# A change to a kernel

A Trainium2 kernel in raw Bass. Each change is traced through the code before it is run; then its result is given, and at the end why.

## The inputs

From the reference program:

~~~python
kernel_name = 'mk_seq_postln_d4_jaxref_r8_5e3ff8'
~~~

The reference program's inputs, by name, type and shape:

~~~text
L0_attn_hidden_states: float32 [1, 1024, 512]
L0_attn_up_w: float32 [128, 512]
L0_attn_gate_w: float32 [128, 512]
L0_attn_local_point: float32 [128]
L0_attn_local_approx_output: float32 [512, 128]
L0_attn_fuse_weight: float32 [512, 128, 6]
L0_attn_discount_factor: float32 [6]
L0_attn_ffn_gate_w: float32 [1248, 512]
L0_attn_ffn_up_w: float32 [1248, 512]
L0_attn_ffn_down_w: float32 [512, 1248]
L0_ffn_W_org: float32 [512, 512]
L0_ffn_lora_down: float32 [8, 512, 64]
L0_ffn_lora_up: float32 [8, 64, 512]
L0_ffn_lora_keys: float32 [8, 128]
L0_ffn_Wq: float32 [128, 512]
L1_attn_weight_qkv: float32 [6144, 512]
L1_attn_weight_proj: float32 [512, 4096]
L1_ffn_gate_w: int32 [512, 1792]
L1_ffn_gate_z: int32 [4, 1792]
L1_ffn_gate_s: float32 [4, 1792]
L1_ffn_up_w: int32 [512, 1792]
L1_ffn_up_z: int32 [4, 1792]
L1_ffn_up_s: float32 [4, 1792]
L1_ffn_down_w: int32 [1792, 512]
L1_ffn_down_z: int32 [14, 512]
L1_ffn_down_s: float32 [14, 512]
L2_attn_Win: float32 [64, 512]
L2_attn_bin: float32 [64]
L2_attn_ln1_w: float32 [4, 64]
L2_attn_ln1_b: float32 [4, 64]
L2_attn_phz_re: float32 [4, 64]
L2_attn_phz_im: float32 [4, 64]
L2_attn_lc_re: float32 [4, 64]
L2_attn_lc_im: float32 [4, 64]
L2_attn_sc_lin: float32 [4, 64]
L2_attn_ln2_w: float32 [4, 64]
L2_attn_ln2_b: float32 [4, 64]
L2_attn_W1: float32 [4, 256, 64]
L2_attn_b1: float32 [4, 256]
L2_attn_W2: float32 [4, 64, 256]
L2_attn_b2: float32 [4, 64]
L2_attn_lnl_w: float32 [64]
L2_attn_lnl_b: float32 [64]
L2_attn_Wout: float32 [512, 64]
L2_attn_bout: float32 [512]
L2_ffn_W_base: float32 [512, 512]
L2_ffn_b_base: float32 [512]
L2_ffn_A: float32 [64, 512]
L2_ffn_B: float32 [512, 64]
L2_ffn_WL: float32 [64, 512]
L2_ffn_WR: float32 [512, 64]
L3_attn_wq_w: float32 [512, 512]
L3_attn_wq_b: float32 [512]
L3_attn_wk_w: float32 [16, 512]
L3_attn_wk_b: float32 [16]
L3_attn_wv_w: float32 [16, 512]
L3_attn_wv_b: float32 [16]
L3_attn_wo_w: float32 [512, 512]
L3_attn_wo_b: float32 [512]
L3_ffn_w_gate: int32 [1376, 512]
L3_ffn_w_up: int32 [1376, 512]
L3_ffn_w_down: int32 [512, 1376]
L3_ffn_scale_gate: float32 []
L3_ffn_scale_up: float32 []
L3_ffn_scale_down: float32 []
~~~

## The kernel

This version passes the check below. Parts that the changes do not touch are left out, as marked.

~~~python
from contextlib import ExitStack
import numpy as np
import concourse.bass as bass
from concourse import mybir
F32 = mybir.dt.float32
F32R = mybir.dt.float32r
BF16 = mybir.dt.bfloat16
I32 = mybir.dt.int32
ALU = mybir.AluOpType
ACT = mybir.ActivationFunctionType
AX = mybir.AxisListType
P = 128
TOK = 1024
DIM = 512
NT = TOK // P
KC = DIM // P
HALF = 512
# ... lines 18 to 20 left out
class Chip:
    def __init__(self, nc, ctx):
        self.nc, self.ctx = nc, ctx
        self.x_tok = self.sb("x_tok", [P, NT, DIM], F32)
        self.x_feat = self.sb("x_feat", [P, KC, TOK], F32)
# ... lines 26 to 34 left out
        self.ffn_base["loaded"] = [0, 0]
# ... lines 36 to 38 left out
    def sb(self, name, shape, dt, ctx=None):
        return (ctx or self.ctx).enter_context(self.nc.sbuf_tensor(name, shape, dt))
    def sem(self, name):
        return self.ctx.enter_context(self.nc.semaphore(name))
class Tail:
    NAMES = ("out_ready", "out_taken", "ln_step", "var_ready", "std_ready", "normed", "transposed", "feat_ready")
    def __init__(self, chip, out_bank, tr_bank, last=False):
        self.c, self.out_bank, self.tr_bank, self.last = chip, out_bank, tr_bank, last
# ... lines 47 to 50 left out
    def dve(self, dve, t, bias=None):
        c, nc = self.c, self.c.nc
        row = c.x_tok[:, t, :]
        def step(ins):
            c.ln_count += 1
            ins.then_inc(self.ln_step, 1)
            dve.wait_ge(self.ln_step, c.ln_count)
        dve.wait_ge(self.out_ready, self.base + t + 1)
        if bias is None:
            nc.vector.tensor_tensor(row, row, self.out_bank[t % 2][:, :], ALU.add).then_inc(self.out_taken, 1)
            dve.wait_ge(self.out_taken, self.base + t + 1)
        else:
            nc.vector.tensor_tensor(row, row, self.out_bank[t % 2][:, :], ALU.add).then_inc(self.out_taken, 1)
            dve.wait_ge(self.out_taken, self.base + t + 1)
            step(nc.vector.tensor_tensor(row, row, bias[:, :], ALU.add))
        step(nc.vector.bn_stats(c.stats[:, t, :], row))
        nc.vector.bn_aggr(c.mean_var[:, t, :], c.stats[:, t, :]).then_inc(self.var_ready, 1)
        dve.wait_ge(self.std_ready, self.base + t + 1)
        step(nc.vector.reciprocal(c.rstd[:, t:t + 1], c.std[:, t:t + 1]))
        nc.vector.tensor_scalar(row, row, c.mean_var[:, t, 0:1], c.rstd[:, t:t + 1],
                                ALU.subtract, ALU.mult).then_inc(self.normed, 1)
    def act_std(self, act, t):
        c, nc = self.c, self.c.nc
        act.wait_ge(self.var_ready, self.base + t + 1)
        nc.scalar.activation(c.std[:, t:t + 1], c.mean_var[:, t, 1:2], ACT.Sqrt,
                             bias=c.eps[:, 0:1]).then_inc(self.std_ready, 1)
    def act_copy(self, act, t):
        c, nc = self.c, self.c.nc
        act.wait_ge(self.transposed, self.base + t + 1)
        src = self.tr_bank[t % 2][:, :].rearrange("p (k n) -> p k n", k=KC)
        nc.scalar.copy(c.x_feat[:, :, t * P:(t + 1) * P], src).then_inc(self.feat_ready, 1)
# ... lines 82 to 89 left out
    def pe(self, pe, t):
# ... lines 91 to 96 left out
        for k in range(KC):
            ins = nc.tensor.transpose(self.tr_bank[t % 2][:, k * P:(k + 1) * P],
# ... lines 99 to 123 left out
class FfnFront:
    UP = 2 * KC * P
    def __init__(self, c, name, weights, zeros=None, scales=None, scale=None, down_too=True):
# ... lines 127 to 129 left out
        self.width = self.UP + (DIM if down_too else 0)
        self.stage = c.sb(f"{name}_stage", [P, 2, self.width], F32, self.scope)
        self.raw = self.stage.bitcast(I32) if down_too else self.stage
        self.loaded = c.ffn_loaded
# ... lines 134 to 140 left out
    def load_tile(self, sp, f, slot):
        sp.dma_start(self.raw[:, slot, :], self.weights[f]).then_inc(self.loaded[slot], 16)
    def load_zeros_scales(self, sp, f):
        sp.dma_start(self.z_int[:, :], self.zeros[f].partition_broadcast(P)).then_inc(self.zs_loaded, 16)
        sp.dma_start(self.s_all[:, :], self.scales[f].partition_broadcast(P)).then_inc(self.zs_loaded, 16)
    def load_first(self, sp):
# ... lines 147 to 149 left out
        if self.scale is not None:
            for i, one in enumerate(self.scale):
                sp.dma_start(self.sc[:, i:i + 1], one.partition_broadcast(P)).then_inc(self.scale_loaded, 16)
        self.load_tile(sp, 1, 1)
def swiglu(c, front, down=None, last=None,
# ... lines 155 to 161 left out
    with ExitStack() as own:
        def sb(n, shape, dt, scope=own):
            return c.sb(f"{name}_{n}", shape, dt, scope)
        def sem(n):
            return c.sem(f"{name}_{n}")
        stage, w_int = front.stage, front.raw
        with ExitStack() as up_stage:
            x = sb("x", [P, 2, KC, TOK], F32R, up_stage)
            w_up = sb("w_up", [P, 2, 2, up_width], F32R, up_stage)
            gate = sb("gate", [P, HALF], F32, up_stage)
# ... lines 172 to 176 left out
        wd = sb("wd", [P, 2, tiles, DIM], F32R)
        part_h = sb("part_h", [P, 2, 2, per, P], F32R)
        up_size = (2 * KC * TOK + 4 * up_width + HALF + (2 if zeros is None else 4) * width + 3)
        down_size = 2 * tiles * DIM + 4 * per * P
        sb("above_both", [P, max(8, up_size - down_size + 64)], F32)
        w_down = sb("w_down", [P, tiles, DIM], F32)
        hidden = sb("hidden", [P, tiles, TOK], F32)
        g_bank, u_bank = c.bank[0:2], c.bank[2:4]
        tail = Tail(c, c.bank[4:6], c.bank[6:8], last is not None)
# ... lines 186 to 188 left out
        loaded = c.ffn_loaded
# ... lines 190 to 195 left out
        def split_h(engine, t, g, part):
            src = hidden[:, groups[g].start:groups[g].stop, t * P:(t + 1) * P]
            n, u = len(groups[g]), 2 * t + g
            if part == 0:
# ... lines 200 to 203 left out
                nc.scalar.copy(part_h[:, g, 0, 0:n, :], src).then_inc(h_hi, 1)
            else:
                engine.wait_ge(h_hi, base["h_hi"] + u + 1)
                nc.vector.tensor_tensor(part_h[:, g, 1, 0:n, :], src, part_h[:, g, 0, 0:n, :].bitcast(F32),
# ... lines 208 to 216 left out
        with nc.Block() as block:
# ... lines 218 to 240 left out
            def _(pe):
                if extra_pe is not None:
                    extra_pe[0](pe)
                def gate_and_up(f, slot, first):
                    pe.wait_ge(w_lo, base["w_lo"] + f + 1)
                    for half in range(2):
# ... lines 247 to 250 left out
                        for which, bank, done in ((0, g_bank, gate_done), (1, u_bank, up_done)):
                            for k in range(KC):
                                at = (which * KC + k) * P
                                for n, (w_part, x_part) in enumerate(PASSES):
                                    ins = nc.tensor.matmul(bank[half][:, :], w_up[:, slot, w_part, at:at + P],
                                                           x[:, x_part, k, half * HALF:(half + 1) * HALF],
# ... lines 257 to 280 left out
            def _(act):
                for half in range(2):
                    cols = slice(half * HALF, (half + 1) * HALF)
                    if x_loaded is not None:
                        act.wait_ge(x_loaded[half], 16)
                    nc.scalar.copy(x[:, 0, :, cols], c.x_feat[:, :, cols]).then_inc(x_hi, 1)
                def split_w_up(f, slot, first):
                    if quantised:
                        act.wait_ge(dequantised, base["dequantised"] + f + 1)
                    else:
                        act.wait_ge(loaded[slot], base["loaded"][slot] + 8 * (f - slot) + 16)
# ... lines 292 to 294 left out
                def silu(f, fresh=False):
                    for half in range(2):
# ... lines 297 to 299 left out
                        nc.scalar.activation(gate[:, :], g_bank[half][:, :], ACT.Silu).then_inc(gated, 1)
# ... lines 301 to 329 left out
            def _(dve):
                if scale is not None:
                    dve.wait_ge(scale_loaded, 16 * len(scale))
                def split_w_up(f, slot, first):
                    if zeros is not None:
                        dve.wait_ge(loaded[slot], base["loaded"][slot] + 8 * (f - slot) + 16)
# ... lines 336 to 343 left out
                    elif quantised:
                        dve.wait_ge(loaded[slot], base["loaded"][slot] + 8 * (f - slot) + 16)
# ... lines 346 to 354 left out
                def multiply(f):
                    for half in range(2):
                        dve.wait_ge(gated, base["gated"] + 2 * f + half + 1)
                        dve.wait_ge(up_done, base["up_done"] + 2 * f + half + 1)
                        nc.vector.tensor_tensor(hidden[:, f, half * HALF:(half + 1) * HALF], gate[:, :],
# ... lines 360 to 364 left out
                for half in range(2):
                    dve.wait_ge(x_hi, base["x_hi"] + half + 1)
                    cols = slice(half * HALF, (half + 1) * HALF)
                    nc.vector.tensor_tensor(x[:, 1, :, cols], c.x_feat[:, :, cols], x[:, 0, :, cols].bitcast(F32),
# ... lines 369 to 390 left out
    for slot in range(2):
        base["loaded"][slot] += 16 * len(range(slot, tiles, 2))
def gradient_ffn(c, a):
    nc = c.nc
    G, GRAD_ORDER_MIN, THD = 6, 4, 2.5
    with ExitStack() as own:
        def sb(n, shape):
            return c.sb(f"series_{n}", shape, F32, own)
        with ExitStack() as before_terms:
            w_proj = c.sb("series_w_proj", [P, 2, KC, P], F32, before_terms)
        terms = sb("terms", [P, G + 1, TOK])
        w_fuse = sb("w_fuse", [P, G + 1, DIM])
        delta, keep = sb("delta", [P, TOK]), sb("keep", [P, TOK])
# ... lines 404 to 410 left out
        def stream(sp):
            sp.dma_start(w_proj[:, :, :, :], a["L0_proj"]).then_inc(proj_loaded, 16)
            for half in range(2):
                cols = slice(half * HALF, (half + 1) * HALF)
                sp.dma_start(c.x_feat[:, :, cols], a["x_feat"].rearrange("(k p) n -> p k n", p=P)[:, :, cols])\
                    .then_inc(x_loaded[half], 16)
        def loads(sp):
            sp.dma_start(point[:, :], a["L0_point"]).then_inc(small_loaded, 16)
            sp.dma_start(disc[:, :], a["L0_disc"].partition_broadcast(P)).then_inc(small_loaded, 16)
            sp.dma_start(w_fuse[:, :, :], a["L0_fuse"]).then_inc(fuse_loaded, 16)
            sp.dma_start(c.x_tok[:, :, :], a["x_tok"].rearrange("(t p) n -> p t n", p=P)).then_inc(tok_loaded, 16)
        def project(pe):
            pe.wait_ge(proj_loaded, 16)
            for half in range(2):
                pe.wait_ge(x_loaded[half], 16)
                for which in range(2):
                    for k in range(KC):
                        ins = nc.tensor.matmul(c.bank[4 + 2 * which + half][:, :], w_proj[:, which, k, :],
                                               c.x_feat[:, k, half * HALF:(half + 1) * HALF],
# ... lines 430 to 441 left out
        def make_terms(dve):
# ... lines 443 to 452 left out
            for half in range(2):
                cols = slice(half * HALF, (half + 1) * HALF)
                nc.vector.tensor_copy(terms[:, 0, cols], c.bank[4 + half][:, :])
                then(nc.vector.tensor_scalar(delta[:, cols], c.bank[6 + half][:, :], point[:, 0:1], None,
# ... lines 457 to 470 left out
def product_tiles(c, pe, tail, w, t, chunks=KC):
# ... lines 472 to 474 left out
    for k in range(chunks):
        ins = nc.tensor.matmul(tail.out_bank[t % 2][:, :], c.x_feat[:, k, t * P:(t + 1) * P], w[:, k, :],
                               start=k == 0, stop=k == chunks - 1)
    ins.then_inc(tail.out_ready, 1)
def lora_then_single_key(c, a, load_ahead):
# ... lines 480 to 483 left out
    with ExitStack() as own:
        def sb(n, shape):
            return c.sb(f"lora_{n}", shape, F32, own)
        def sem(n):
            return c.sem(f"lora_{n}")
        w_org, w_eff = sb("w_org", [P, KC, DIM]), sb("w_eff", [P, KC, DIM])
        down, up, up_c = sb("down", [P, RC, DIM]), sb("up", [P, RC, DIM]), sb("up_c", [P, RC, DIM])
# ... lines 491 to 495 left out
        wv, wo = sb("wv", [P, KV, DIM]), sb("wo", [P, SLOTS, PER, DIM])
        pair, wo_sum, w_values = sb("pair", [P, 2, DIM]), sb("wo_sum", [P, KV, DIM]), sb("w_values", [P, KC, DIM])
        tail = Tail(c, c.bank[4:6], c.bank[6:8])
# ... lines 499 to 505 left out
        with nc.Block() as block:
# ... lines 507 to 566 left out
            def _(act):
                act.wait_ge(top_ready, 1)
                nc.scalar.activation(e[:, :], c.bank[1][:, 0:E], ACT.Exp, bias=neg[:, 0:1], scale=K ** -0.5)\
# ... lines 570 to 574 left out
            def _(dve):
# ... lines 576 to 582 left out
                nc.vector.tensor_scalar(mean[:, :], mean[:, :], 1.0 / TOK, None, ALU.mult).then_inc(mean_ready, 1)
# ... lines 584 to 621 left out
class TwoLorasWeights:
    def __init__(self, c, own):
        self.base, self.bias = c.sb("two_base", [P, KC, DIM], F32, own), c.sb("two_bias", [P, DIM], F32, own)
        self.low, self.high = c.sb("two_low", [64, 2, DIM], F32, own), c.sb("two_high", [64, 2, DIM], F32, own)
        self.loaded, self.base_loaded = c.sem("two_loaded"), c.sem("two_base_loaded")
    def load(self, sp, a):
        sp.dma_start(self.low[:, :, :], a["L2_low"]).then_inc(self.loaded, 16)
        sp.dma_start(self.high[:, :, :], a["L2_high"]).then_inc(self.loaded, 16)
        sp.dma_start(self.base[:, :, :], a["L2_base"]).then_inc(self.base_loaded, 16)
        sp.dma_start(self.bias[:, :], a["L2_bias"].partition_broadcast(P)).then_inc(self.base_loaded, 16)
def two_loras(c, weights):
    nc = c.nc
    R, SCALING = 64, 16 / 64
    with ExitStack() as own:
        def sb(n, shape):
            return c.sb(f"two_{n}", shape, F32, own)
        def sem(n):
            return c.sem(f"two_{n}")
        base, bias, low, high = weights.base, weights.bias, weights.low, weights.high
        w_eff = sb("w_eff", [P, KC, DIM])
        low_sum, high_sum = sb("low_sum", [R, DIM]), sb("high_sum", [R, DIM])
        tail = Tail(c, c.bank[4:6], c.bank[6:8])
        loaded, base_loaded = weights.loaded, weights.base_loaded
        summed, delta_ready, eff_ready = sem("summed"), sem("delta"), sem("eff")
        with nc.Block() as block:
# ... lines 647 to 662 left out
            def _(dve):
                dve.wait_ge(loaded, 32)
# ... lines 665 to 671 left out
                for t in range(NT):
                    tail.dve(dve, t, bias)
C_DIM, C_DEPTH, C_FF = 64, 4, 256
class Rotation:
    LEVELS = 10
    def __init__(self, c):
        self.c = c
        self.wave = c.sb("wave", [P, C_DEPTH, TOK], F32)
        self.decay = c.sb("decay", [P, C_DEPTH], F32)
        self.start = c.sb("scan_start", [P, C_DEPTH], F32)
        self.half_ready = c.sem("rot_done")
    def scratch(self, own):
        c = self.c
        self.other = c.sb("rot_other", [P, C_DEPTH, TOK // 2], F32, own)
        self.tmp = c.sb("rot_tmp", [P, C_DEPTH, TOK // 2], F32, own)
        self.par = c.sb("rot_par", [P, 4, C_DEPTH], F32, own)
        self.turn = c.sb("rot_turn", [P, self.LEVELS, 2, C_DEPTH], F32, own)
        self.small = c.sb("rot_small", [P, 8, C_DEPTH], F32, own)
        self.sign = c.sb("rot_sign", [P, 1], F32, own)
        self.loaded, self.step = c.sem("rot_loaded"), c.sem("rot_step")
# ... lines 692 to 694 left out
    def load(self, sp, a):
        sp.dma_start(self.par[:, :, :], a["L2_par"]).then_inc(self.loaded, 16)
# ... lines 697 to 702 left out
    def dve(self, dve):
        nc, small, par = self.c.nc, self.small, self.par
        count = 0
        def then(ins):
            nonlocal count
            count += 1
            ins.then_inc(self.turn_step, 1)
            dve.wait_ge(self.turn_step, count)
        tt, ts, stt = nc.vector.tensor_tensor, nc.vector.tensor_scalar, nc.vector.scalar_tensor_tensor
        big, zero, re, im, size, root, length = (small[:, i, :] for i in range(7))
        dve.wait_ge(self.loaded, 16)
        then(stt(re, par[:, 0, :], -1.0, par[:, 0, :], ALU.mult, ALU.max))
        then(stt(im, par[:, 1, :], -1.0, par[:, 1, :], ALU.mult, ALU.max))
        then(tt(big, re, im, ALU.max))
        then(ts(zero, big, 0.0, None, ALU.is_equal))
        then(tt(length, big, zero, ALU.add))
        then(nc.vector.reciprocal(size, length))
        then(tt(re, par[:, 0, :], size, ALU.mult))
        then(tt(im, par[:, 1, :], size, ALU.mult))
        then(tt(re, re, zero, ALU.add))
        then(tt(size, re, re, ALU.mult))
        then(tt(root, im, im, ALU.mult))
        tt(size, size, root, ALU.add).then_inc(self.size_ready, 1)
        dve.wait_ge(self.root_ready, 1)
        then(tt(length, big, root, ALU.mult))
        nc.vector.tensor_copy(length, length).then_inc(self.size_ready, 1)
        then(nc.vector.reciprocal(size, root))
        then(tt(re, re, size, ALU.mult))
        then(tt(im, im, size, ALU.mult))
        then(tt(size, re, re, ALU.mult))
        then(tt(root, im, im, ALU.mult))
        then(tt(size, size, root, ALU.add))
        then(ts(size, size, -0.5, 1.5, ALU.mult, ALU.add))
        turn = self.turn
        then(tt(turn[:, 0, 0, :], re, size, ALU.mult))
        then(tt(turn[:, 0, 1, :], im, size, ALU.mult))
        for n in range(1, self.LEVELS):
            cos, sin = turn[:, n - 1, 0, :], turn[:, n - 1, 1, :]
            then(tt(re, cos, cos, ALU.mult))
            then(tt(im, sin, sin, ALU.mult))
            then(tt(turn[:, n, 0, :], re, im, ALU.subtract))
            then(stt(turn[:, n, 1, :], cos, 2.0, sin, ALU.mult, ALU.mult))
        nc.vector.tensor_copy(re, re).then_inc(self.turns_ready, 1)
    def pool(self, pool):
# ... lines 747 to 754 left out
        for half, (re, im, sign) in enumerate(((1.0, 0.0, 1.0), (0.0, 1.0, -1.0))):
            rows = slice(half * C_DIM, (half + 1) * C_DIM)
            nc.gpsimd.memset(wave[rows, :, 0:1], re)
            nc.gpsimd.memset(other[rows, :, 0:1], im)
            then(nc.gpsimd.memset(self.sign[rows, :], sign))
        pool.wait_ge(self.turns_ready, 1)
        for level in range(self.LEVELS):
            n = 1 << level
            cos, sin = (self.turn[:, level, i, :].unsqueeze(2).to_broadcast([P, C_DEPTH, n]) for i in range(2))
            src, dst = slice(0, n), slice(n, 2 * n)
            then(mul(tmp[:, :, src], other[:, :, src], sin, ALU.mult))
            then(mul(wave[:, :, dst], wave[:, :, src], cos, ALU.mult))
            then(mul(wave[:, :, dst], wave[:, :, dst], tmp[:, :, src], ALU.subtract))
            if level < self.LEVELS - 1:
                then(mul(tmp[:, :, src], wave[:, :, src], sin, ALU.mult))
                then(mul(other[:, :, dst], other[:, :, src], cos, ALU.mult))
                then(mul(other[:, :, dst], other[:, :, dst], tmp[:, :, src], ALU.add))
        pool.wait_ge(self.loaded, 16)
        then(mul(tmp[:, :, 0], self.par[:, 2, :], wave[:, :, 1], ALU.mult))
        then(mul(tmp[:, :, 1], self.par[:, 3, :], other[:, :, 1], ALU.mult))
        then(mul(tmp[:, :, 0], tmp[:, :, 0], tmp[:, :, 1], ALU.subtract))
        nc.gpsimd.tensor_scalar(self.start[:, :], tmp[:, :, 0], self.sign[:, 0:1], None, ALU.mult)\
            .then_inc(self.half_ready, 1)
def conv_stack(c, a, load_ahead):
# ... lines 779 to 795 stand in the diff
        twice = sb("twice", [P, NT, 2, LOW])
# ... lines 797 to 837 stand in the diff
                ins.then_inc(const, 1)
                def root(n):
                    for half in range(2):
                        tiles = slice(half * HT, (half + 1) * HT)
                        pool.wait_ge(var_ready, 2 * n + half + 1)
                        nc.gpsimd.tensor_tensor(rstd[:, tiles], var[:, tiles], power[:, tiles], ALU.pow)\
                            .then_inc(rstd_ready, 1)
                def prepare(i, first):
                    if not first:
                        pool.wait_ge(ff_ready, 4 * i)
                    nc.gpsimd.tensor_copy(w1[:, :], w1_all[:, i, :]).then_inc(w1_ready, 1)
                    if not first:
                        pool.wait_ge(hidden_ready, 4 * i)
                    nc.gpsimd.tensor_copy(col[:, :], cols[:, i, :]).then_inc(col_ready, 1)
                    root(2 * i)
                    root(2 * i + 1)
                prepare(0, True)
                with pool.Fori(1, C_DEPTH) as i:
                    prepare(i, False)
# ... lines 857 to 863 stand in the diff
                                               c.x_feat[:, k, t * P:(t + 1) * P], w_in[:, k, :],
                                               start=k == 0, stop=k == KC - 1)
                ins.then_inc(h_in, 1)
                def transposes(n):
                    for half in range(2):
                        pe.wait_ge(normed, 2 * n + half + 1)
                        for t in range(NT // 2):
                            ins = nc.tensor.transpose(tr_bank[half][:, t * P:(t + 1) * P],
                                                      twice[:, half * NT // 2 + t, :, :]
                                                      .rearrange("p a d -> p (a d)"), c.ident[:, :])
                        ins.then_inc(turned_up, 1)
                def layer(i):
                    transposes(2 * i)
                    for half in range(2):
                        pe.wait_ge(back_ready, 2 * i + half + 1)
                        for t in range(half * NT // 2, (half + 1) * NT // 2):
                            ins = nc.tensor.matmul(half_bank[half][:, t % HT * LOW:(t % HT + 1) * LOW],
                                                   back[:, t * P:(t + 1) * P], fold_sc[:, i, :],
                                                   start=True, stop=True)
                        ins.then_inc(conv_ready, 1)
                    transposes(2 * i + 1)
                    pe.wait_ge(w1_ready, i + 1)
                    for half in range(2):
                        pe.wait_ge(n2_ready, 2 * i + half + 1)
                        for f in range(FT):
                            nc.tensor.matmul(ff_bank[2 * half + f][:, :], w1[:, f * P:(f + 1) * P],
                                             normed2[:, half * HALF:(half + 1) * HALF],
                                             start=True, stop=True).then_inc(ff_ready, 1)
                    for half in range(2):
                        pe.wait_ge(hidden_ready, 4 * i + 2 * half + 2)
                        for t in range(half * NT // 2, (half + 1) * NT // 2):
                            for f in range(FT):
                                ins = nc.tensor.matmul(half_bank[half][:, t % HT * LOW:(t % HT + 1) * LOW],
# ... lines 897 to 903 stand in the diff
                pe.wait_ge(n2_ready, 2 * C_DEPTH + 2)
                for t in range(NT):
                    if t >= 2:
                        pe.wait_ge(tail.out_taken, tail.base + t - 1)
                    nc.tensor.matmul(tail.out_bank[t % 2][:, :], normed2[:, t * P:(t + 1) * P], w_out[:, :],
                                     start=True, stop=True).then_inc(tail.out_ready, 1)
                    if t:
                        tail.pe(pe, t - 1)
                tail.pe(pe, NT - 1)
            @block.scalar
            def _(act):
                act.wait_ge(loaded, LOADS)
# ... lines 916 to 922 stand in the diff
                    for half in range(2):
                        act.wait_ge(turned_up, 4 * i + half + 1)
                        nc.scalar.activation(y[:, half * HALF:(half + 1) * HALF], tr_bank[half][:, :], ACT.Silu,
                                             scale=col[:, 0:1], bias=col[:, 1:2])\
                            .then_inc(y_ready, 1)
                    affine(2 * i + 1, col[0:LOW, 2:3], col[0:LOW, 3:4])
                    for half in range(2):
# ... lines 930 to 937 stand in the diff
            def _(dve):
                state_of = {"count": 0, "base": 0}
                def then(ins):
                    state_of["count"] += 1
                    ins.then_inc(step, 1)
                    dve.wait_ge(step, state_of["base"] + state_of["count"])
                tt, ts = nc.vector.tensor_tensor, nc.vector.tensor_scalar
                def tiles(half):
                    return slice(half * HT, (half + 1) * HT)
                def by_tile(x, half):
                    return x[:, tiles(half)].unsqueeze(2).to_broadcast([P, HT, LOW])
                def flat(half):
                    return h[:, tiles(half), :].rearrange("p t d -> p (t d)")
                def norm(n, copies, update=None):
                    for half in range(2):
                        at = tiles(half)
                        if update is not None:
                            update(half)
                        then(nc.vector.tensor_reduce(total[:, at], h[:, at, :], AX.X, ALU.add))
                        then(ts(mean[:, at], total[:, at], 1.0 / LOW, None, ALU.mult))
                        then(tt(centred[:, at, :], h[:, at, :], by_tile(mean, half), ALU.subtract))
                        then(tt(square[:, at, :], centred[:, at, :], centred[:, at, :], ALU.mult))
                        then(nc.vector.tensor_reduce(total[:, at], square[:, at, :], AX.X, ALU.add))
                        ts(var[:, at], total[:, at], 1.0 / LOW, EPS, ALU.mult, ALU.add).then_inc(var_ready, 1)
                    for half in range(2):
                        at = tiles(half)
                        dve.wait_ge(rstd_ready, 2 * n + half + 1)
                        for j in range(copies):
                            ins = tt(twice[:, at, j, :], centred[:, at, :], by_tile(rstd, half), ALU.mult)
                        ins.then_inc(normed, 1)
                dve.wait_ge(loaded, LOADS)
# ... lines 969 to 971 left out
                for half in range(2):
                    then(tt(h[:, tiles(half), :], half_bank[half][:, 0:HT * LOW].rearrange("p (t d) -> p t d", t=HT),
                            rows[:, 2 * C_DEPTH, :].unsqueeze(1).to_broadcast([P, HT, LOW]), ALU.add))
                norm(0, 2)
                PRE, STEPS = state_of["count"], 30
                with dve.Fori(0, C_DEPTH) as i:
                    state_of["count"], state_of["base"] = PRE, STEPS * i
                    for half in range(2):
                        part = slice(half * HALF, (half + 1) * HALF)
                        dve.wait_ge(y_ready, 2 * i + half + 1)
                        then(tt(turned[:, part], y[:, part], rot.wave[:, i, part], ALU.mult))
                        before = rot.start[:, bass.ds(i, 1)] if half == 0 else state[:, HALF - 1:HALF]
                        then(nc.vector.tensor_tensor_scan(state[:, part],
                                                          rot.decay[:, bass.ds(i, 1)].to_broadcast([P, HALF]),
                                                          turned[:, part], before, ALU.mult, ALU.add))
                        tt(back[:, part], state[:, part], rot.wave[:, i, part], ALU.mult).then_inc(back_ready, 1)
                    def add_conv(half):
                        dve.wait_ge(conv_ready, 2 * i + half + 1)
                        then(tt(flat(half), flat(half), half_bank[half][:, 0:HT * LOW], ALU.add))
                    def add_mlp(half):
                        dve.wait_ge(mlp_ready, 2 * i + half + 1)
                        then(tt(flat(half), flat(half), half_bank[half][:, 0:HT * LOW], ALU.add))
                        then(tt(h[:, tiles(half), :], h[:, tiles(half), :],
                                rows[:, bass.ds(i, 1), :].to_broadcast([P, HT, LOW]), ALU.add))
                    norm(2 * i + 1, 1, add_conv)
                    norm(2 * i + 2, 2, add_mlp)
# ... lines 998 to 1004 stand in the diff
SPLIT = 3 * 2 * HD
SHIFTED = SPLIT + 4
def attention_plan():
    order = list(range(NT))
    def max_units(i):
        keys = (order[i] + 1) * P
        found = []
        for lo in range(0, keys, HALF):
            n = min(HALF, keys - lo)
            per = HALF // n
            found += [(range(h, min(h + per, HEADS)), lo, n) for h in range(0, HEADS, per)]
        return found
    plan, pending, step, value_lag = [], [], 0, 5
    n_max = n_score = n_value = 0
    def later(steps, *event):
        pending.append((step + steps, event))
    def flush(everything=False):
        while pending and (everything or min(pending)[0] <= step):
            at = pending.index(min(pending, key=lambda x: x[0]))
            _, event = pending.pop(at)
            plan.append(event)
            if event[0] == "value" and event[4] and event[3] % 4 == 3:
# ... lines 1027 to 1069 left out
class AttentionWeights:
    def __init__(self, c, own):
        def sb(n, shape):
            return c.sb(f"mqa_{n}", shape, F32, own)
        self.wq, self.wo = sb("wq", [P, KC, DIM]), sb("wo", [P, KC, DIM])
        self.wk = sb("wk", [P, KC, 2, P])
        self.bq, self.bk, self.bo = sb("bq", [P, KC]), sb("bk", [P, 2]), sb("bo", [P, DIM])
        self.w_loaded, self.wo_loaded = c.sem("mqa_w_loaded"), c.sem("mqa_wo_loaded")
    def load(self, sp, a):
        for dst, src in ((self.wk, "A_wk"), (self.bk, "A_bk"), (self.wq, "A_wq"), (self.bq, "A_bq")):
            sp.dma_start(dst[:], a[src]).then_inc(self.w_loaded, 16)
        sp.dma_start(self.wo[:, :, :], a["A_wo"]).then_inc(self.wo_loaded, 16)
        sp.dma_start(self.bo[:, :], a["A_bo"].partition_broadcast(P)).then_inc(self.wo_loaded, 16)
def causal_attention(c, weights, load_ahead):
# ... lines 1084 to 1089 left out
    with ExitStack() as own:
        def sb(n, shape, dt=F32, scope=own):
            return c.sb(f"mqa_{n}", shape, dt, scope)
        def sem(n):
            return c.sem(f"mqa_{n}")
        wq, wo, wk, bq, bk, bo = weights.wq, weights.wo, weights.wk, weights.bq, weights.bk, weights.bo
        stack = sb("stack", [P, PAIRS, TOK], F32R)
        q_hi, q_lo = sb("q_hi", [P, 2, TOK], F32R), sb("q_lo", [P, 2, TOK], F32R)
        keys = sb("keys", [P, 2, TOK], F32R)
        v_feat, v = sb("v_feat", [P, TOK]), sb("v", [P, NT, 2 * HD])
        ident_b, hide_k, hide_q = sb("ident_b", [P, P], BF16), sb("hide_k", [P, P], BF16), sb("hide_q", [P, 4, P], BF16)
        top, shift = sb("top", [P, 2, 2, HEADS]), sb("shift", [P, 2, 2, 2, PAIRS], F32R)
        both = sb("both", [P, HEADS])
        rows = sb("rows", [4 * PAIRS, 2, P], F32R)
        prob = sb("prob", [P, PROBS, HALF])
        o_sb = sb("o_sb", [P, 2, HALF])
        inv = sb("inv", [P, 4, 2, 2])
        attn, a_feat = sb("attn", [P, 2, DIM]), sb("a_feat", [P, 2, KC, P])
        max_bank, score_bank, value_bank = [c.bank[0], c.bank[1], c.bank[7]], c.bank[2:4], c.bank[4:6]
        turn_bank = c.bank[6]
        w_loaded, wo_loaded, const = weights.w_loaded, weights.wo_loaded, sem("const")
# ... lines 1111 to 1122 left out
        def cols(t):
            return slice(t * P, (t + 1) * P)
        with nc.Block() as block:
            @block.sync
            def _(sp):
                load_ahead(sp)
                for m in range(KC):
                    sp.wait_ge(q_split, 2 * m + 2)
                    for j in range(4):
                        src = slice(32 * j, 32 * j + 32)
                        for slot, part in enumerate((q_hi, q_hi, q_lo)):
                            sp.dma_start(stack[32 * slot:32 * slot + 32, 4 * m + j, :].bitcast(F32),
                                         part[src, m % 2, :].bitcast(F32))\
                                .then_inc(stacked[m], 16)
                for event in plan:
                    if event[0] == "shift_rows":
                        i = event[1]
                        sp.wait_ge(turn_taken, turn_use[event] + 1)
                        sp.dma_start(stack[SPLIT:SHIFTED, :, cols(order[i])].bitcast(F32), rows[:, i % 2, :].bitcast(F32))\
                            .then_inc(rows_sent[i % 2], 16)
            @block.gpsimd
            def _(pool):
                nc.gpsimd.memset(ident_b[:, :], 0.0)
                nc.gpsimd.memset(hide_k[:, :], 0.0)
                nc.gpsimd.memset(hide_q[:, :, :], 0.0).then_inc(const, 1)
                pool.wait_ge(const, 1)
# ... lines 1149 to 1152 left out
                nc.gpsimd.affine_select(out=hide_q[:, :, :], in_=hide_q[:, :, :], compare_op=ALU.is_ge, fill=HIDE,
                                        base=0, pattern=[[0, 4], [1, P]], channel_multiplier=-1).then_inc(const, 1)
            @block.tensor
            def _(pe):
                pe.wait_ge(w_loaded, 64)
                for head in range(2):
                    for half in range(2):
                        for k in range(KC):
                            ins = nc.tensor.matmul(c.bank[4 + 2 * head + half], wk[:, k, head, :],
                                                   c.x_feat[:, k, half * HALF:(half + 1) * HALF],
                                                   start=k == 0, stop=k == KC - 1)
                        ins.then_inc(k_ready, 1)
                for m in range(KC):
                    for half in range(2):
# ... lines 1167 to 1169 left out
                        for k in range(KC):
                            ins = nc.tensor.matmul(c.bank[n % 4], wq[:, k, cols(m)],
                                                   c.x_feat[:, k, half * HALF:(half + 1) * HALF],
# ... lines 1173 to 1175 left out
                for t in range(NT):
                    ins = nc.tensor.transpose(c.bank[4][:, t * 2 * HD:(t + 1) * 2 * HD], v_feat[SPLIT:P, cols(t)],
# ... lines 1178 to 1181 left out
                pe.wait_ge(const, 2)
                for event in plan:
# ... lines 1184 to 1187 left out
                    if kind == "max":
# ... lines 1189 to 1191 left out
                        for at, head in enumerate(heads):
# ... lines 1193 to 1196 left out
                            ins = nc.tensor.matmul(out[:, at * width:(at + 1) * width],
                                                   stack[0:SPLIT, head // 2, cols(qt)],
# ... lines 1199 to 1209 left out
                    elif kind == "score":
# ... lines 1211 to 1216 left out
                        ins = nc.tensor.matmul(score_bank[n % 2], keys[0:SHIFTED, head, cols(kt)],
                                               stack[0:SHIFTED, 4 * g:4 * g + 4, cols(qt)],
# ... lines 1219 to 1232 left out
                    elif kind == "heads":
                        four = 2 * i + event[2]
                        pe.wait_ge(o_copied, four + 1)
                        for j in range(4):
                            ins = nc.tensor.transpose(turn_bank[:, cols(j)], o_sb[:, four % 2, cols(j)], c.ident[:, :])
                        ins.then_inc(heads_turned, 1)
                    elif kind == "turn":
                        pe.wait_ge(turn_taken, turn_use[("heads", i, 1)] + 1)
                        for k in range(KC):
                            ins = nc.tensor.transpose(turn_bank[:, cols(k)], attn[:, i % 2, cols(k)], c.ident[:, :])
# ... lines 1243 to 1251 left out
                    elif kind == "feat":
                        pe.wait_ge(normed, i + 1)
                        for k in range(KC):
                            ins = nc.tensor.transpose(turn_bank[:, cols(k)], c.x_tok[:, qt, cols(k)], c.ident[:, :])
                        ins.then_inc(feat_turned, 1)
            @block.scalar
            def _(act):
                act.wait_ge(w_loaded, 64)
                for head in range(2):
                    for half in range(2):
                        part, bank = slice(half * HALF, (half + 1) * HALF), c.bank[4 + 2 * head + half]
                        act.wait_ge(k_ready, 2 * head + half + 1)
                        if head == 0:
                            nc.scalar.activation(v_feat[SPLIT:P, part], bank[SPLIT:P, :], ACT.Identity,
                                                 bias=bk[SPLIT:P, 0:1])
                        nc.scalar.activation(keys[0:SPLIT, head, part], bank[0:SPLIT, :], ACT.Identity,
                                             bias=bk[0:SPLIT, head:head + 1]).then_inc(k_rounded, 1)
                for n in range(2 * KC):
# ... lines 1270 to 1273 left out
                    nc.scalar.activation(q_hi[:, m % 2, half * HALF:(half + 1) * HALF], c.bank[n % 4], ACT.Identity,
                                         bias=bq[:, m:m + 1]).then_inc(q_rounded, 1)
                for event in plan:
# ... lines 1277 to 1303 left out
                    elif kind == "std":
                        act.wait_ge(var_ready, i + 1)
                        nc.scalar.activation(c.std[:, qt:qt + 1], c.mean_var[:, qt, 1:2], ACT.Sqrt,
                                             bias=c.eps[:, 0:1]).then_inc(std_ready, 1)
                    elif kind == "feat":
                        act.wait_ge(feat_turned, i + 1)
                        nc.scalar.copy(c.x_feat[:, :, cols(qt)], turn_bank.rearrange("p (k n) -> p k n", k=KC))\
                            .then_inc(turn_taken, 1)
            @block.vector
            def _(dve):
# ... lines 1314 to 1326 left out
                for head in range(2):
                    for half in range(2):
                        part, bank = slice(half * HALF, (half + 1) * HALF), c.bank[4 + 2 * head + half]
# ... lines 1330 to 1332 left out
                for n in range(2 * KC):
                    m, half = divmod(n, 2)
                    part = slice(half * HALF, (half + 1) * HALF)
# ... lines 1336 to 1343 left out
                for event in plan:
# ... lines 1345 to 1347 left out
                    segments = -(-(qt + 1) * P // HALF)
                    if kind == "max":
                        _, _, n, heads, lo, width = event
                        dve.wait_ge(max_ready, n + 1)
                        nc.vector.tensor_reduce(top[:, i % 2, lo // HALF, heads[0]:heads[-1] + 1],
# ... lines 1353 to 1369 left out
                    elif kind == "heads":
# ... lines 1371 to 1377 left out
                        for g in range(2):
                            at = (2 * four + g) * P
                            dst = attn[:, i % 2, at:at + P].rearrange("p (j h d) -> p j h d", j=4, h=2)
                            ins = tt(dst, parts[:, g, :, :, 0:HD],
# ... lines 1382 to 1420 left out
def up_tiles(w, tiles):
    w = np.asarray(w)
    w = np.pad(w, ((0, 0), (0, tiles * P - w.shape[1])))
    return w.reshape(KC, P, tiles, P).transpose(2, 1, 0, 3).reshape(tiles, P, KC * P)
def down_tiles(w, tiles):
    w = np.asarray(w)
    return np.pad(w, ((0, tiles * P - w.shape[0]), (0, 0))).reshape(tiles, P, w.shape[1])
def chunks(w):
    return w.reshape(-1, P, w.shape[1]).transpose(1, 0, 2)
def layout(v):
    v = {k: np.asarray(x) for k, x in v.items()}
    x = np.asarray(v["L0_attn_hidden_states"])[0]
    a = {"x_tok": x, "x_feat": x.T}
    a["L1_w"] = np.concatenate([up_tiles(v["L1_ffn_gate_w"], 14), up_tiles(v["L1_ffn_up_w"], 14),
                                down_tiles(v["L1_ffn_down_w"], 14)], 2)
    for n, k in (("z", "z"), ("s", "s")):
        g, u, d = (np.asarray(v[f"L1_ffn_{w}_{k}"]) for w in ("gate", "up", "down"))
        cols = lambda m: m.reshape(KC, 14, P).transpose(1, 0, 2).reshape(14, KC * P)
        a["L1_" + n] = np.concatenate([cols(g), cols(u), d], 1)
    a["L3_w"] = np.concatenate([up_tiles(v["L3_ffn_w_gate"].T, 11), up_tiles(v["L3_ffn_w_up"].T, 11),
                                down_tiles(v["L3_ffn_w_down"].T, 11)], 2)
    for n in ("scale_gate", "scale_up", "scale_down"):
        a["L3_" + n] = v["L3_ffn_" + n].reshape(1)
    a["L0_w"] = np.concatenate([up_tiles(v["L0_attn_ffn_gate_w"].T, 10), up_tiles(v["L0_attn_ffn_up_w"].T, 10)], 2)
    a["L0_down"] = down_tiles(v["L0_attn_ffn_down_w"].T, 10).transpose(1, 0, 2)
    a["L0_proj"] = np.stack([chunks(v["L0_attn_up_w"].T), chunks(v["L0_attn_gate_w"].T)], 1)
    a["L0_fuse"] = np.concatenate([v["L0_attn_local_approx_output"].T[:, None],
                                   v["L0_attn_fuse_weight"].transpose(1, 2, 0)], 1)
    a["L0_point"] = v["L0_attn_local_point"].reshape(P, 1)
    a["L0_disc"] = v["L0_attn_discount_factor"]
    a["L0_org"] = chunks(v["L0_ffn_W_org"].T)
    a["L0_lora_down"] = chunks(v["L0_ffn_lora_down"].transpose(0, 2, 1).reshape(DIM, DIM))
    a["L0_up"] = chunks(v["L0_ffn_lora_up"].reshape(DIM, DIM))
    a["L0_wq"] = chunks(v["L0_ffn_Wq"].T)
    a["L0_keys"] = v["L0_ffn_lora_keys"].T
    qkv = v["L1_attn_weight_qkv"].reshape(8, 6, P, DIM)
    a["L1_wv"] = qkv[:, 5].transpose(1, 0, 2)
    a["L1_wo"] = v["L1_attn_weight_proj"].reshape(DIM, 8, 4, P).transpose(1, 3, 2, 0)
    k_w, k_b = v["L3_attn_wk_w"].T, v["L3_attn_wk_b"]
    wk, bk = np.zeros((DIM, 2, P), k_w.dtype), np.zeros((P, 2), k_b.dtype)
    for head in range(2):
        for slot in range(3):
            at = 32 * slot + HD * head
            wk[:, head, at:at + HD], bk[at:at + HD, head] = k_w, k_b
    wk[:, 0, SPLIT:SPLIT + HD], bk[SPLIT:SPLIT + HD, 0] = v["L3_attn_wv_w"].T, v["L3_attn_wv_b"]
    a["A_wk"] = wk.reshape(KC, P, 2, P).transpose(1, 0, 2, 3)
    a["A_bk"] = bk
    a["A_wq"], a["A_wo"] = chunks(v["L3_attn_wq_w"].T), chunks(v["L3_attn_wo_w"].T)
    a["A_bq"], a["A_bo"] = v["L3_attn_wq_b"].reshape(KC, P).T, v["L3_attn_wo_b"]
# ... lines 1470 to 1482 stand in the diff
    return a
def kernel(**inputs):
    import concourse.bacc as bacc
    from concourse.bass_utils import run_bass_kernel_spmd
    nc = bacc.Bacc("TRN2", target_bir_lowering=False, num_devices=1)
    arrays = {f"in_{k}": np.ascontiguousarray(v) for k, v in layout(inputs).items()}
    args = {k[3:]: nc.dram_tensor(k, v.shape, mybir.dt.from_np(v.dtype), kind="ExternalInput").ap()
            for k, v in arrays.items()}
    out = nc.dram_tensor("out_0_dram", (TOK, DIM), F32, kind="ExternalOutput").ap()
    build(nc, args, out)
    r = run_bass_kernel_spmd(nc, [arrays], core_ids=[0])
    return r.results[0]["out_0_dram"].reshape(1, TOK, DIM)
~~~

## The check

Each version is built for the chip and then run in the instruction-level simulator with its race detector on. The run must end, and the outputs must be finite and agree with the reference within bounds. A version can fail by a data race, a semaphore race, a deadlock, NaN or inf, wrong values, a read of memory that it has not written, or a refusal by the build. The simulator fills memory that was never written with NaN and refuses most reads of bytes that still belong to an earlier tile.

## Change 1, to the kernel above

~~~diff
--- before.py
+++ after.py
@@ -779,17 +779,17 @@
     nc, rot = c.nc, c.rot
     FT = C_FF // P
     LOW = C_DIM
+    ONE = 96
     with ExitStack() as own:
         def sb(n, shape):
             return c.sb(f"conv_{n}", shape, F32, own)
         def sem(n):
             return c.sem(f"conv_{n}")
-        w_in, w_out = sb("w_in", [P, KC, LOW]), sb("w_out", [LOW, DIM])
-        w1_all, w2 = sb("w1_all", [LOW, C_DEPTH, C_FF]), sb("w2", [P, C_DEPTH, FT, LOW])
-        w1 = sb("w1", [LOW, C_FF])
-        cols, col, last_cols = sb("cols", [P, C_DEPTH, 4 + FT]), sb("col", [P, 4 + FT]), sb("last_cols", [LOW, 2])
+        w_in, w_out = sb("w_in", [P, KC, LOW]), sb("w_out", [ONE + 1, DIM])
+        w1_all, w2 = sb("w1_all", [ONE + 1, C_DEPTH, C_FF]), sb("w2", [P, C_DEPTH, FT, LOW])
+        w1 = sb("w1", [ONE + 1, C_FF])
+        cols, col, last_cols = sb("cols", [P, C_DEPTH, 4]), sb("col", [P, 4]), sb("last_cols", [LOW, 2])
         rows = sb("rows", [P, 2 * C_DEPTH + 1, LOW])
-        out_bias = sb("out_bias", [P, DIM])
         fold = sb("fold", [P, LOW])
         fold_sc = sb("fold_sc", [P, C_DEPTH, LOW])
         h, centred, square = sb("h", [P, NT, LOW]), sb("centred", [P, NT, LOW]), sb("square", [P, NT, LOW])
@@ -797,41 +797,46 @@
         total, mean, var, rstd = sb("total", [P, NT]), sb("mean", [P, NT]), sb("var", [P, NT]), sb("rstd", [P, NT])
         power = sb("power", [P, NT])
         y, turned, state, back = sb("y", [P, TOK]), sb("turned", [P, TOK]), sb("state", [P, TOK]), sb("back", [P, TOK])
-        normed2, hidden = sb("normed2", [LOW, TOK]), sb("hidden", [P, FT, TOK])
+        normed2, hidden = sb("normed2", [ONE + 1, TOK]), sb("hidden", [P, FT, TOK])
         tail = Tail(c, c.bank[4:6], c.bank[6:8])
         tr_bank, half_bank, ff_bank = c.bank[0:2], (c.bank[2], c.bank[7]), c.bank[3:7]
         HT = NT // 2
-        loaded, const = sem("loaded"), sem("const")
+        in_loaded, loaded, const = sem("in_loaded"), sem("loaded"), sem("const")
         step, h_in = sem("step"), sem("h_in")
         var_ready, rstd_ready = sem("var_ready"), sem("rstd_ready")
         normed, turned_up, y_ready = sem("normed"), sem("transposed"), sem("y_ready")
         back_ready, conv_ready = sem("back_ready"), sem("conv_ready")
         w1_ready, ff_ready, hidden_ready, mlp_ready = sem("w1_ready"), sem("ff_ready"), sem("hidden"), sem("mlp")
         n2_ready, col_ready = sem("n2_ready"), sem("col_ready")
-        LOADS = 16 * 10
+        LOADS = 16 * 8
         with nc.Block() as block:
             @block.sync
             def _(sp):
-                for dst, src in ((w_in, "C_in"), (w_out, "C_out"), (w1_all, "C_w1"), (w2, "C_w2"), (cols, "C_cols"),
+                sp.dma_start(w_in[:, :, :], a["C_in"]).then_inc(in_loaded, 16)
+                for dst, src in ((w_out, "C_out"), (w1_all, "C_w1"), (w2, "C_w2"), (cols, "C_cols"),
                                  (last_cols, "C_last")):
                     sp.dma_start(dst[:], a[src]).then_inc(loaded, 16)
                 for i, src in enumerate(("C_b2", "C_sc")):
                     part = rows[:, i * C_DEPTH:(i + 1) * C_DEPTH, :]
                     sp.dma_start(part, a[src].partition_broadcast(P)).then_inc(loaded, 16)
                 sp.dma_start(rows[:, 2 * C_DEPTH, :], a["C_bin"].partition_broadcast(P)).then_inc(loaded, 16)
-                sp.dma_start(out_bias[:, :], a["C_bout"].partition_broadcast(P)).then_inc(loaded, 16)
                 load_ahead(sp)
             @block.gpsimd
             def _(pool):
                 nc.gpsimd.memset(power[:, :], -0.5).then_inc(const, 1)
+                pool.wait_ge(const, 1)
+                nc.gpsimd.memset(normed2[LOW:ONE + 1, :], 0.0).then_inc(const, 1)
+                pool.wait_ge(const, 2)
                 nc.gpsimd.memset(fold[:, :], 0.0).then_inc(const, 1)
-                pool.wait_ge(const, 2)
+                pool.wait_ge(const, 3)
+                nc.gpsimd.memset(normed2[ONE:ONE + 1, :], 1.0).then_inc(const, 1)
+                pool.wait_ge(const, 4)
                 nc.gpsimd.affine_select(out=fold[:, :], in_=fold[:, :], compare_op=ALU.not_equal, fill=1.0,
                                         base=0, pattern=[[-1, LOW]], channel_multiplier=1).then_inc(const, 1)
-                pool.wait_ge(const, 3)
+                pool.wait_ge(const, 5)
                 nc.gpsimd.affine_select(out=fold[:, :], in_=fold[:, :], compare_op=ALU.not_equal, fill=1.0,
                                         base=-LOW, pattern=[[-1, LOW]], channel_multiplier=1).then_inc(const, 1)
-                pool.wait_ge(const, 4)
+                pool.wait_ge(const, 6)
                 pool.wait_ge(loaded, LOADS)
                 for i in range(C_DEPTH):
                     ins = nc.gpsimd.tensor_tensor(fold_sc[:, i, :], fold[:, :], rows[:, C_DEPTH + i, :], ALU.mult)
@@ -857,7 +862,7 @@
                 root(2 * C_DEPTH)
             @block.tensor
             def _(pe):
-                pe.wait_ge(loaded, LOADS)
+                pe.wait_ge(in_loaded, 16)
                 for t in range(NT):
                     for k in range(KC):
                         ins = nc.tensor.matmul(half_bank[t // HT][:, t % HT * LOW:(t % HT + 1) * LOW],
@@ -897,7 +902,7 @@
                                                        hidden[:, f, t * P:(t + 1) * P], w2[:, i, f, :],
                                                        start=f == 0, stop=f == FT - 1)
                         ins.then_inc(mlp_ready, 1)
-                pe.wait_ge(const, 5)
+                pe.wait_ge(const, 7)
                 with pe.Fori(0, C_DEPTH) as i:
                     layer(i)
                 transposes(2 * C_DEPTH)
@@ -916,7 +921,7 @@
                 def affine(n, weight, bias):
                     for half in range(2):
                         act.wait_ge(turned_up, 2 * n + half + 1)
-                        nc.scalar.activation(normed2[:, half * HALF:(half + 1) * HALF], tr_bank[half][0:LOW, :],
+                        nc.scalar.activation(normed2[0:LOW, half * HALF:(half + 1) * HALF], tr_bank[half][0:LOW, :],
                                              ACT.Identity, scale=weight, bias=bias).then_inc(n2_ready, 1)
                 with act.Fori(0, C_DEPTH) as i:
                     act.wait_ge(col_ready, i + 1)
@@ -930,8 +935,8 @@
                         for f in range(FT):
                             act.wait_ge(ff_ready, 4 * i + 2 * half + f + 1)
                             nc.scalar.activation(hidden[:, f, half * HALF:(half + 1) * HALF],
-                                                 ff_bank[2 * half + f][:, :], ACT.Silu,
-                                                 bias=col[:, 4 + f:5 + f]).then_inc(hidden_ready, 1)
+                                                 ff_bank[2 * half + f][:, :], ACT.Silu)\
+                                .then_inc(hidden_ready, 1)
                 affine(2 * C_DEPTH, last_cols[:, 0:1], last_cols[:, 1:2])
                 tail.act(act)
             @block.vector
@@ -998,7 +1003,7 @@
                     assert state_of["count"] == PRE + STEPS, state_of
                 state_of["count"], state_of["base"] = PRE + STEPS * C_DEPTH, 0
                 for t in range(NT):
-                    tail.dve(dve, t, out_bias)
+                    tail.dve(dve, t)
 HEADS, HD = 32, 16
 PROBS = 8
 PAIRS = HEADS // 2
@@ -1470,13 +1475,14 @@
     twice = lambda m: np.concatenate([m.T, m.T], 0)
     g = lambda n: v["L2_attn_" + n]
     a["L2_par"] = np.stack([twice(g(n)) for n in ("phz_re", "phz_im", "lc_re", "lc_im")], 1)
-    a["C_in"], a["C_out"] = chunks(g("Win").T), g("Wout").T
-    a["C_w1"] = g("W1").transpose(2, 0, 1)
+    a["C_in"] = chunks(g("Win").T)
+    gap = 96 - 64
+    a["C_out"] = np.concatenate([np.pad(g("Wout").T, ((0, gap), (0, 0))), g("bout")[None]], 0)
+    a["C_w1"] = np.concatenate([np.pad(g("W1").transpose(2, 0, 1), ((0, gap), (0, 0), (0, 0))), g("b1")[None]], 0)
     a["C_w2"] = g("W2").reshape(4, 64, 2, P).transpose(3, 0, 2, 1)
-    a["C_cols"] = np.concatenate([np.stack([twice(g(n)) for n in ("ln1_w", "ln1_b", "ln2_w", "ln2_b")], 2),
-                                  g("b1").reshape(4, 2, P).transpose(2, 0, 1)], 2)
+    a["C_cols"] = np.stack([twice(g(n)) for n in ("ln1_w", "ln1_b", "ln2_w", "ln2_b")], 2)
     a["C_last"] = np.stack([g("lnl_w"), g("lnl_b")], 1)
-    a["C_b2"], a["C_sc"], a["C_bin"], a["C_bout"] = g("b2"), g("sc_lin"), g("bin"), g("bout")
+    a["C_b2"], a["C_sc"], a["C_bin"] = g("b2"), g("sc_lin"), g("bin")
     a["L2_low"] = np.stack([v["L2_ffn_A"], v["L2_ffn_WL"]], 1)
     a["L2_high"] = np.stack([v["L2_ffn_B"].T, v["L2_ffn_WR"].T], 1)
     a["L2_base"], a["L2_bias"] = chunks(v["L2_ffn_W_base"].T), v["L2_ffn_b_base"]
~~~

### Trace

1. Diff in order.
 - `ONE = 96`. `w_out`, `w1_all`, `w1` and `normed2` go from 64 to 97 partitions. `cols` and `col` lose their FT columns. `out_bias` is removed.
 - New semaphore `in_loaded`; LOADS goes from 16*10 to 16*8.
 - The sync queue loads `w_in` under `in_loaded`, and the `C_bout` load is gone.
 - The pool gains two memsets of `normed2`, and its `const` waits are renumbered.
 - The tensor engine starts on `in_loaded` 16 instead of `loaded`; its `const` wait goes from 5 to 7.
 - `affine` writes `normed2[0:LOW]`; the hidden Silu loses its bias.
 - `tail.dve(dve, t)` loses its bias.
 - The host side builds `C_out`, `C_w1` and `C_cols` anew and drops `C_bout`.

2. Space. A tile's bytes are reserved per partition, so 64 to 97 partitions adds nothing. `out_bias` frees 2048 bytes and `cols`/`col` free 40. The total shrinks.

3. LOADS count. The first loop issues w_out, w1_all, w2, cols, last_cols: 5. C_b2 and C_sc make 7, C_bin makes 8. 8*16 = 128 = LOADS. All increments must land, so the wait means all eight have landed. `in_loaded` has one DMA and one wait of 16, which is its full count.

4. Host shapes against tiles. `g("Wout").T` is (64, 512); padding 32 gives 96 rows, and `bout[None]` makes (97, 512), matching `w_out [97, DIM]`. W1 transposed is (64, 4, 256), padded to (96, 4, 256); `b1[None]` is (1, 4, 256), so (97, 4, 256) matches `w1_all`. The old reshape of b1 to (4, 2, P) agrees with (4, 256): column f*P+p of `w1` carries b1[i, f, p], the value formerly in `col[p, 4+f]`. The stacked C_cols is (128, 4, 4), as `cols` is. The columns still read, `col[:, 0:1]`, `1:2`, `col[0:LOW, 2:3]` and `3:4`, all exist.

5. The const count. power memset: 1. `normed2[LOW:ONE + 1]` zero: 2. fold: 3. `normed2[ONE:ONE + 1]` one: 4. The affine_selects: 5 and 6. After the loop over `fold_sc`, `ins.then_inc(const, 1)`: 7. The tensor engine waits for 7, so no wait exceeds what is produced and none falls short.

6. Could the one-row at partition 96 be overwritten by the late zero memset? The zero covers 64 to 96 and the one covers 96 only. The Trainium skill's GPSIMD page says consecutive Pool instructions are not a barrier between cores, so a wait matters. `pool.wait_ge(const, 2)` stands after the zero memset and before the one. Order is held: row 96 ends at 1.0, rows 64 to 95 at 0.0.
 The fold chain keeps its waits too: memset at 3, `wait_ge(const, 4)`, select to 5, wait 5, select to 6, wait 6. Since one engine raises `const` in a waited chain, no different increment can satisfy a wait early until the last.

7. Operand legality. The memset `[64:97]` spans 33 partitions from 64, and the other starts at 96; both starts are quadrant starts. Passing lines use starts at 64 (`wave[rows, ...]`) and 96 (`v_feat[SPLIT:P, ...]`). GPSIMD touches SBUF only here. The matmul has `w1[:, f*P:(f+1)*P]` as [97, 128] and `normed2[:, half]` as [97, 512], both from partition 0, output one bank of 512 fp32. The final one has [97, 128] against [97, 512]. A contraction of 97 fits in 128.

8. Do the activation writes to `normed2` collide with the memsets? The scalar engine writes rows 0 to 63, the pool 64 to 96: disjoint rows. The tensor engine reads all 97. Rows 0 to 63 are gated by `n2_ready`, e.g. i=0, half 0: value 1; half 1: 2; i=3, half 1: 8; final: `2 * C_DEPTH + 2` = 10. Rows 64 to 96 are gated by `pe.wait_ge(const, 7)` placed before the Fori, so they are covered for every trip and for the w_out product.
 Rewriting rows 0 to 63 in a later layer waits for `turned_up`, raised by transposes the tensor engine issues after the earlier ff matmuls; matmuls complete in program order. This reuse is unaltered.

9. The wait on `loaded` gone from the tensor engine: what did it protect? w_in, w2 and w_out; c.x_feat comes from the preceding Block.
 - w_in: its DMA is the only one on `in_loaded`, and the first matmuls wait for 16.
 - w2: first read after `pe.wait_ge(const, 7)`; the seventh increment comes from a pool instruction behind `pool.wait_ge(loaded, LOADS)`. Covered transitively.
 - w_out: read later still, covered likewise.
 - w1: read after `w1_ready`, whose pool copy follows the same loaded wait.
 The earlier start can write `half_bank`, banks 2 and 7, sooner, but within this Block no earlier instruction accesses those banks. The vector engine's reading side in lines 969 to 971 is left out; `h_in` is still raised after the eight tiles.

10. Does dropping the bias leave `col` unprotected? `prepare(i)` overwrites `col` after `hidden_ready` 4*i. For i=1 that is 4, the last hidden activation of layer 0. That activation waits `ff_ready` 4, whose matmul waited `n2_ready` 2, raised by the second affine, the last reader of `col`. The y activations reach the affine through `y_ready`, the scan, `back_ready`, the conv and `turned_up`. So all reads of `col` have finished. `w1` is replaced after `ff_ready` 4*i, so its matmuls, now the bias carriers, are done as well.

11. Is a Silu without bias sound? The swiglu block issues `nc.scalar.activation(gate[:, :], g_bank[half][:, :], ACT.Silu)` in the same form. The sum W1·x + 0·0 + 1·b1 equals the old biased value, and both operands are fp32.

12. The tail. With bias None, `tail.dve` adds the bank to the row, raises `out_taken`, waits on it, then runs bn_stats. One `step` fewer per tile means `ln_count` rises by one less together with `ln_step`, so the pair stays equal. `out_taken` still rises once per tile, so `tail.base + t - 1` is met: t=2 waits base+1, t=7 base+6. bout now arrives once, through row 96.

13. Weighing. Every count agrees and each new read has a writer in front of it. The riskiest access is the tensor engine's read of `normed2` rows 64 to 96, closed by `pe.wait_ge(const, 7)` together with the wait of 2 between the overlapping memsets; next is w2 without a direct load wait, closed by that same seventh increment. A pass is the forecast. What remains open is the left-out lines and the one added semaphore against the 256 on the core, of which some are reserved, whose total cannot be formed.

Verdict before the run: it passes the check (chance of passing: 91 in 100).

### Result

The version passed the check.

## Why change 1 passed

A near version failed with a data race:

~~~text
RaceCondition: Serialization hazard (Pool instruction with Q7 core 4 writing SBUF partitions 64-79 then Pool instruction with Q7 core 0 writing SBUF partitions 64-79): the earlier instruction is Pool instruction #78 and engine Pool is only synchronized with Pool instructions through #77 when the current instruction issues; two Q7 cores both reading, or both writing, the same 16 SBUF partitions at the same time can corrupt data and hang the Pool engine (seen on trn2 hardware). Make the Pool engine wait for the earlier instruction's completion before it issues the current one.
Earlier instruction:
[cut]
~~~

From that version to this one:

~~~diff
--- before.py
+++ after.py
@@ -825,14 +825,17 @@
             def _(pool):
                 nc.gpsimd.memset(power[:, :], -0.5).then_inc(const, 1)
+                pool.wait_ge(const, 1)
                 nc.gpsimd.memset(normed2[LOW:ONE + 1, :], 0.0).then_inc(const, 1)
+                pool.wait_ge(const, 2)
                 nc.gpsimd.memset(fold[:, :], 0.0).then_inc(const, 1)
                 pool.wait_ge(const, 3)
-                nc.gpsimd.memset(normed2[ONE:ONE + 1, :], 1.0)
+                nc.gpsimd.memset(normed2[ONE:ONE + 1, :], 1.0).then_inc(const, 1)
+                pool.wait_ge(const, 4)
                 nc.gpsimd.affine_select(out=fold[:, :], in_=fold[:, :], compare_op=ALU.not_equal, fill=1.0,
                                         base=0, pattern=[[-1, LOW]], channel_multiplier=1).then_inc(const, 1)
-                pool.wait_ge(const, 4)
+                pool.wait_ge(const, 5)
                 nc.gpsimd.affine_select(out=fold[:, :], in_=fold[:, :], compare_op=ALU.not_equal, fill=1.0,
                                         base=-LOW, pattern=[[-1, LOW]], channel_multiplier=1).then_inc(const, 1)
-                pool.wait_ge(const, 5)
+                pool.wait_ge(const, 6)
                 pool.wait_ge(loaded, LOADS)
                 for i in range(C_DEPTH):
@@ -900,5 +903,5 @@
                                                        start=f == 0, stop=f == FT - 1)
                         ins.then_inc(mlp_ready, 1)
-                pe.wait_ge(const, 6)
+                pe.wait_ge(const, 7)
                 with pe.Fori(0, C_DEPTH) as i:
                     layer(i)
~~~

The delicate place is the Pool start-up. `power` and `fold` start at partition 0, so core 4 writes partitions 64-79. `normed2[LOW:ONE + 1, :]` starts at partition 64, and cores are counted from the operand's start, so core 0 writes 64-79. Different tensors and disjoint bytes do not help. The message supplies the rule: two Q7 cores must not both write the same 16 partitions at once. The GPSIMD page supplies the reason order is missing: consecutive Pool instructions are no barrier.

The near version had no wait between the `power` memset and the zero memset. Its message, core 4 and then core 0 on 64-79, fits that pair; it prints no operands, so the pair is likely, not named. `pool.wait_ge(const, 1)` closes it. `pool.wait_ge(const, 2)` closes the reverse change of core before `fold`.

The memset of `normed2[ONE:ONE + 1, :]` puts core 0 on partition 96, where `fold` has core 6. `pool.wait_ge(const, 3)` guards it on one side. The near version gave that memset no increment, so its following select was unordered with it; `pool.wait_ge(const, 4)` now orders them. That second exposure was not run by itself. The seven increments match `pe.wait_ge(const, 7)`.

On a chip. No chip run of this version is shown, and a pass in the simulator leaves that open.

The trace in hindsight. The forecast was right, but for an incomplete reason. Step 6 decided the Pool order by byte overlap of the two `normed2` memsets. That pair was already ordered in the near version: `const` reaches 3 only after power, zero and fold are all complete. The real hazard is the change of core for the same partitions between `power`, `normed2` and `fold`; no step asks it, and step 7 looks at start partitions only for legality. Step 6 does list the wait of 4, without that role. Counts recomputed: 8 loads, 128; 97 rows; 2048 and 40 bytes; 7 increments. Step 9 rested partly on left-out lines for `c.x_feat` and the readers of `half_bank`; the pass settles these and the semaphore total for the checker only.

To carry over. When a change adds Pool writes that start at another partition than their neighbours on that engine, map each operand's Q7 cores from its own start, and check for a completion wait wherever two cores write the same 16 partitions, even in different tensors.
